# A change to a kernel

A Trainium2 kernel in raw Bass. Each change is traced through the code before it is run; then its result is given, and at the end why.

## The inputs

The reference program's inputs, by name, type and shape:

~~~text
x: float32 [2048, 512]
adj: float32 [2048, 2048]
L0_gnn_W_seq: float32 [512, 512]
L0_gnn_a1: float32 [32]
L0_gnn_a2: float32 [32]
L0_gnn_W_out: float32 [512, 512]
L0_gnn_b_out: float32 [512]
L0_ffn_gate: float32 [8, 512]
L0_ffn_corr_bias: float32 [8]
L0_ffn_w1: float32 [8, 256, 256]
L0_ffn_w2: float32 [8, 256, 256]
L0_ffn_fc1_w: float32 [256, 512]
L0_ffn_fc2_w: float32 [512, 256]
L0_ffn_up_w: float32 [2048, 512]
L0_ffn_down_w: float32 [512, 2048]
~~~

## The kernel

This version passes the check below. Parts that the changes do not touch are left out, as marked.

~~~python
from contextlib import ExitStack
import concourse.bass as bass
from concourse import mybir
f32 = mybir.dt.float32
f16 = mybir.dt.float16
f8 = mybir.dt.float8e4
f32r = mybir.dt.float32r
u8 = mybir.dt.uint8
u32 = mybir.dt.uint32
ALU = mybir.AluOpType
ACT = mybir.ActivationFunctionType
AX = mybir.AxisListType
P = 128
N = 2048
D = 512
H = 16
DH = D // H
T = N // P
# ... lines 19 to 22 left out
IC = 1024
IT = IC // P
NIC = N // IC
# ... lines 26 to 29 left out
E, LAT, INTER, SH = 8, 256, 256, 2048
TC = 512
NC_ = N // TC
TT = TC // P
KL, KI, FS = LAT // P, INTER // P, SH // P
EPS = 1e-5
ALPHA = 0.2
STEEP = 2.0 ** 60
ONE8, NEG8 = 56, 184
VTOP = 2.0 ** 14
def build(nc, x, adjT, w_seq, a1, a2, w_out, b_out, gateT, corr, w1T, w2T, fc1T, fc2T, upT, downT,
          ident_in, lower_in, out):
    s1_dram = nc.dram_tensor("s1_rows", (H, N), f32, kind="Internal").ap()
    x1_dram = nc.dram_tensor("x1_rows", (N, D), f32, kind="Internal").ap()
    w_dram = nc.dram_tensor("expert_weight_rows", (E, N), f32, kind="Internal").ap()
    ctx = ExitStack()
    with ctx:
        def sem(name):
            return ctx.enter_context(nc.semaphore(name))
        bank = [ctx.enter_context(nc.psum_tensor(f"bank{i}", [P, 512], f32)) for i in range(8)]
        SB0 = -(-nc.sbuf_base // 32) * 32
        def place(name, off, shape, dt=f32):
            return nc.alloc_sbuf_tensor_at(name, [P] + shape, dt, offset=SB0 + 4 * off)[:]
        WORDS = (nc.sbuf_usable_end - SB0) // 4
        O_ARENA = T * H * W1
        hid_t = place("hid", 0, [O_ARENA])
        arena = place("arena", O_ARENA, [WORDS - O_ARENA])
        def at(off, words, dt=f32):
            v = arena[:, off - O_ARENA:off - O_ARENA + words]
            return v if dt == f32 else v.bitcast(dt)
        O_ADJ, O_V, O_M, O_VS, O_VT, O_S1B, O_SUM = O_ARENA, 16640, 24832, 41216, 43328, 44384, 46432
        O_SMALL = O_SUM + 4 * IT * WD
        adj8 = at(O_ADJ, 8192, f8).rearrange("p (j i) -> p j i", j=T)
        adjw = at(O_ADJ, 8192, u32).rearrange("p (j i) -> p j i", j=T)
        x_sb = at(O_M, 8192).rearrange("p (t d) -> p t d", t=T)
        xnT = at(O_M + 8192, 8192).rearrange("p (k n) -> p k n", k=KD)
        m8 = at(O_M, 16384, f8).rearrange("p (b j i) -> p b j i", b=MB, j=T)
        mu8 = at(O_M, 16384, u8).rearrange("p (b j i) -> p b j i", b=MB, j=T)
        mw = at(O_M, 16384, u32).rearrange("p (b j i) -> p b j i", b=MB, j=T)
        adj_in = hid_t[:, 0:AB * N].rearrange("p (b i) -> p b i", b=AB)
        wseq_sb = hid_t[:, AB * N:AB * N + KD * D].rearrange("p (k n) -> p k n", k=KD)
# ... lines 71 to 76 stand in the diff
        sums = at(O_SUM, 2 * IT * WD).rearrange("p (b t c) -> p b t c", b=2, t=IT)
        scaled = at(O_SUM + 2 * IT * WD, 2 * IT * WD).rearrange("p (b t c) -> p b t c", b=2, t=IT)
        sT = at(O_SUM, N)[0:2 * H, :]
        top = [O_SMALL]
        def small(words, dt=f32):
            top[0] += words
# ... lines 83 to 89 stand in the diff
        bval = small(T * H).rearrange("p (t h) -> p t h", t=T)
        nval = small(T * H).rearrange("p (t h) -> p t h", t=T)
        zval = small(T * H).rearrange("p (t h) -> p t h", t=T)
        zneg = small(T * H).rearrange("p (t h) -> p t h", t=T)
        neg_s2 = small(H * T).rearrange("p (h t) -> p h t", h=H)
        step_bias = small(H * T).rearrange("p (h t) -> p h t", h=H)
        bias_now = small(2 * T).rearrange("p (b t) -> p b t", b=2)
        coef = small(H * T * 2).rearrange("p (h t c) -> p h t c", h=H, t=T)
        wa = small(KD * 2 * H).rearrange("p (k s) -> p k s", k=KD)
        a_sb = small(2 * DH).rearrange("p (s d) -> p s d", s=2)
        stat6 = small(T * 6).rearrange("p (t c) -> p t c", t=T)
        mv = small(T * 2).rearrange("p (t c) -> p t c", t=T)
        std = small(T)
        rstd = small(T)
        vmx = small(T)
        tops = small(H + 1)
        topr = small(H + 1)
        gfac = small(4)
        x_loaded = [sem(f"x_loaded{g}") for g in range(4)]
        adj_loaded = [sem(f"adj_loaded{g}") for g in range(AB)]
        consts_loaded, wseq_loaded = sem("consts_loaded"), sem("wseq_loaded")
        dve_step, act_step = sem("dve_step"), sem("act_step")
        wa_ready, var_ready, std_ready, xn_ready = sem("wa_ready"), sem("var_ready"), sem("std_ready"), sem("xn_ready")
        xt_in_psum, xt_copied, seq_in_psum, v_copied = sem("xt_in_psum"), sem("xt_copied"), sem("seq_in_psum"), sem("v_copied")
        s_in_psum = sem("s_in_psum")
# ... lines 115 to 121 stand in the diff
        DEG_BANK = [bank[0], bank[1], bank[7], bank[6]]
        def setup_loads(sp):
            for g in range(4):
                sp.dma_start(x_sb[:, 4 * g:4 * g + 4, :],
                             x[512 * g:512 * g + 512, :].rearrange("(t p) d -> p t d", p=P)
                             ).then_inc(x_loaded[g], 16)
            for g in range(4):
                sp.wait_ge(x_loaded[g], 16)
            for n in range(T):
                if n >= AB:
                    sp.wait_ge(adj_cast, n - AB + 1)
                sp.dma_start(adj_in[:, n % AB, :], adjT[n * P:(n + 1) * P, :]).then_inc(adj_loaded[n % AB], 16)
        def setup_act(act):
            act.dma_start(ident, ident_in[:, :]).then_inc(consts_loaded, 16)
            act.dma_start(a_sb[:, 0, :], a1[None, :].to_broadcast([P, DH])).then_inc(consts_loaded, 16)
            act.dma_start(a_sb[:, 1, :], a2[None, :].to_broadcast([P, DH])).then_inc(consts_loaded, 16)
            act.dma_start(wseq_sb, w_seq.rearrange("(k p) n -> p k n", p=P)).then_inc(wseq_loaded, 16)
            def copy_xt(g):
                for t in range(4 * g, 4 * g + 4):
                    act.wait_ge(xt_in_psum, t + 1)
                    nc.scalar.copy(xnT[:, :, t * P:(t + 1) * P],
                                   bank[t % 2][:, :].rearrange("p (k n) -> p k n", k=KD)).then_inc(xt_copied, 1)
            def copy_v(*tiles):
                for t in tiles:
                    act.wait_ge(seq_in_psum, t + 1)
                    nc.scalar.copy(v_sb[:, t, :], SEQ_BANK[t % 4][:, :]).then_inc(v_copied, 1)
            def root(g):
                act.wait_ge(var_ready, g + 1)
                nc.scalar.activation(std[:, 4 * g:4 * g + 4], std[:, 4 * g:4 * g + 4], ACT.Sqrt).then_inc(std_ready, 1)
            root(0)
            for g in range(4):
                copy_xt(g)
                if g == 0:
                    root(1)
                copy_v(g)
                if g < 2:
                    root(g + 2)
            for c in range(4):
                act.wait_ge(st_in_psum, c + 1)
                nc.scalar.copy(sT[:, c * 512:(c + 1) * 512], bank[4 + 3 * (c % 2)][0:2 * H, :]).then_inc(st_copied, 1)
            act.wait_ge(st_copied, 4)
            act.dma_start(s1_dram[:, :], sT[0:H, :]).then_inc(s1_stored, 16)
            act.wait_ge(expin_ready, 1)
            nc.scalar.activation(coef.rearrange("p h t c -> p t h c")[:, :, :, 0], zval, ACT.Exp)
            nc.scalar.activation(coef.rearrange("p h t c -> p t h c")[:, :, :, 1], zneg, ACT.Exp)
            nc.scalar.activation(bval, nval, ACT.Exp).then_inc(act_step, 1)
            act.wait_ge(act_step, 1)
            nc.scalar.activation(nval, nval, ACT.Exp, scale=ALPHA).then_inc(exp_ready, 1)
            act.wait_ge(s1_stored, 16)
            for k in range(2):
# ... lines 172 to 178 stand in the diff
                last = nc.gpsimd.tensor_tensor(wa_tmp[:, k].rearrange("p k h d -> p (k h) d"), wseq_sb.rearrange("p k (h d) -> p (k h) d", d=DH),
                                        a_sb[:, k:k + 1, :].to_broadcast([P, KD * H, DH]), ALU.mult)
            last.then_inc(wa_step, 1)
            half = DH // 2
            steps = 1
            rows = wa_tmp.rearrange("p s k h d -> p (s k h) d")
            while half > 1:
                pool.wait_ge(wa_step, steps)
                nc.gpsimd.tensor_tensor(rows[:, :, 0:half], rows[:, :, 0:half], rows[:, :, half:2 * half],
                                        ALU.add).then_inc(wa_step, 1)
                steps += 1
                half //= 2
            pool.wait_ge(wa_step, steps)
# ... lines 192 to 200 stand in the diff
                steps[0] += 1
                ins.then_inc(dve_step, 1)
                dve.wait_ge(dve_step, steps[0])
            def layer_norm(g):
                dve.wait_ge(x_loaded[g], 16)
                tiles = range(4 * g, 4 * g + 4)
                for t in tiles:
                    last = nc.vector.bn_stats(stat6[:, t, :], x_sb[:, t, :])
                step(last)
                for t in tiles:
                    last = nc.vector.bn_aggr(mv[:, t, :], stat6[:, t, :])
                step(last)
                nc.vector.tensor_scalar(std[:, 4 * g:4 * g + 4], mv[:, 4 * g:4 * g + 4, 1], EPS, None,
                                        ALU.add).then_inc(var_ready, 1)
                dve.wait_ge(std_ready, g + 1)
                step(nc.vector.reciprocal(rstd[:, 4 * g:4 * g + 4], std[:, 4 * g:4 * g + 4]))
                for t in tiles:
                    nc.vector.tensor_scalar(x_sb[:, t, :], x_sb[:, t, :], mv[:, t, 0:1], rstd[:, t:t + 1],
                                            ALU.subtract, ALU.mult).then_inc(xn_ready, 1)
            def cast_adjacency(*tiles):
                for t in tiles:
                    dve.wait_ge(adj_loaded[t % AB], 16 * (t // AB + 1))
                    nc.vector.tensor_scalar(adj8[:, t, :], adj_in[:, t % AB, :], -1.0, None, ALU.mult,
                                            saturate=False).then_inc(adj_cast, 1)
            def largest_v(*tiles):
                for t in tiles:
                    dve.wait_ge(v_copied, t + 1)
                    last = nc.vector.reduce_max(vmx[:, t:t + 1], v_sb[:, t, :], AX.X, apply_absolute_value=True)
                return last
            for g in range(4):
                layer_norm(g)
            cast_adjacency(0, 1, 2, 3, 4, 5)
            dve.wait_ge(s_in_psum, 1)
            nc.vector.tensor_copy(s_nat, bank[0][:, :].rearrange("p (t s) -> p t s", t=T)).then_inc(s_copied, 1)
            dve.wait_ge(s_copied, 1)
            nc.vector.reduce_max(tops[:, 0:H], s_nat[:, :, H:].rearrange("p t h -> p h t"), AX.X).then_inc(tops_ready, 1)
            nc.vector.tensor_scalar(neg_s2, s_nat[:, :, H:].rearrange("p t h -> p h t"), -1.0, None, ALU.mult)
            nc.vector.tensor_scalar(step_bias, s_nat[:, :, H:].rearrange("p t h -> p h t"), STEEP, None, ALU.mult)
            dve.wait_ge(topr_ready, 1)
            topb = topr[:, None, 0:H].to_broadcast([P, T, H])
            step(nc.vector.tensor_tensor(zval, s_nat[:, :, 0:H], topb, ALU.add))
# ... lines 242 to 246 left out
            def scale_columns():
                step(largest_v(14, 15))
                nc.vector.reduce_max(tops[:, H:H + 1], vmx, AX.X).then_inc(tops_ready, 1)
                dve.wait_ge(topr_ready, 2)
                step(nc.vector.tensor_scalar(gfac[:, 0:1], topr[:, H:H + 1], 1.0, None, ALU.max))
# ... lines 252 to 255 left out
                step(nc.vector.tensor_scalar(bval, bval, gfac[:, 2:3], None, ALU.mult))
                nc.vector.tensor_scalar(nval, nval, gfac[:, 3:4], None, ALU.mult).then_inc(bn_ready, 1)
            def apply_empty_rows(chunks):
                for c in chunks:
                    words = slice(c * P, (c + 1) * P)
                    dve.wait_ge(deg_in_psum, c + 1)
                    step(nc.vector.tensor_scalar(flag8[:, c * 512:(c + 1) * 512], DEG_BANK[c][:, :], 0.0, float(NEG8),
                                                 ALU.is_equal, ALU.mult))
                    step(nc.vector.tensor_tensor(adjw[:, :, words], adjw[:, :, words],
                                                 flagw[:, None, words].to_broadcast([P, T, P]), ALU.bitwise_or))
            return cast_adjacency, largest_v, scale_columns, apply_empty_rows
        def setup_pe(pe):
            def transpose(g):
                for t in range(4 * g, 4 * g + 4):
                    pe.wait_ge(xn_ready, t + 1)
                    if t >= 2:
                        pe.wait_ge(xt_copied, t - 1)
                    for k in range(KD):
                        last = nc.tensor.transpose(bank[t % 2][:, k * P:(k + 1) * P], x_sb[:, t, k * P:(k + 1) * P], ident)
                    last.then_inc(xt_in_psum, 1)
            def project(*tiles):
                for t in tiles:
                    pe.wait_ge(xt_copied, t + 1)
                    if t >= 4:
                        pe.wait_ge(v_copied, t - 3)
                    for k in range(KD):
                        last = nc.tensor.matmul(SEQ_BANK[t % 4][:, :], xnT[:, k, t * P:(t + 1) * P], wseq_sb[:, k, :],
                                                start=(k == 0), stop=(k == KD - 1))
                    last.then_inc(seq_in_psum, 1)
            def scores(c):
                pe.wait_ge(xt_copied, 4 * c + 4)
                if c >= 2:
                    pe.wait_ge(st_copied, c - 1)
                for k in range(KD):
                    last = nc.tensor.matmul(bank[4 + 3 * (c % 2)][0:2 * H, :], wa[:, k, :], xnT[:, k, c * 512:(c + 1) * 512],
                                            start=(k == 0), stop=(k == KD - 1))
# ... lines 292 to 301 stand in the diff
            project(0)
            transpose(1)
            project(1)
            transpose(2)
            project(2)
            transpose(3)
            project(3)
            pe.wait_ge(wa_ready, 1)
            for c in range(4):
                scores(c)
            pe.wait_ge(xt_copied, T)
            project(4)
            pe.wait_ge(st_copied, 4)
            for t in range(T):
                last = nc.tensor.transpose(bank[0][:, t * 2 * H:(t + 1) * 2 * H], sT[:, t * P:(t + 1) * P],
                                           ident[0:2 * H, 0:2 * H])
            last.then_inc(s_in_psum, 1)
# ... lines 319 to 325 stand in the diff
            pe.wait_ge(v_copied, T)
            degrees(3)
        x1 = hid_t.rearrange("p (t c) -> p t c", t=T)[:, :, 0:D]
        up_sb = place("up_sb", 8448, [KD, SH])
        down_sb = place("down_sb", 16640, [FS, D])
        xhl = [place("xt_high", 41216, [KD, N], f32r), place("xt_low", 33024, [KD, N], f32r)]
        wo_sb = place("wo_sb", 24832, [KD, D])
        xr = place("xr", 26880, [2, D])
        ident2 = place("ident2", 27904, [P])
        bout_sb = place("bout_sb", 28032, [D])
        corr_sb = place("corr_sb", 28544, [E])
        gate_sb = place("gate_sb", 28552, [KD, E])
        lower_sb = place("lower_sb", 28584, [E, E])
        hn = place("hn", 28928, [2, D])
        hT = place("hT", 24832, [2, 2, KD, P], f32r)
        wo_parts = place("wo_parts", 20736, [2, KD, D], f32r)
        bout_parts = place("bout_parts", 29952, [2, D], f32r)
        ones_r = place("ones_r", 28656, [P], f32r)
        pos = place("pos", 30976, [2, D])
        neg = place("neg", 32000, [2, D])
        top[0] = 49408
        def small_at(name, shape, dt=f32):
            words = 1
            for s in shape:
                words *= s
            top[0] += -(-words // 8) * 8
            assert top[0] <= WORDS
            return place(name, top[0] - -(-words // 8) * 8, shape, dt)
        xn2 = small_at("xn2", [2, D])
        gate_hl = small_at("gate_hl", [2, KD, E], f32r)
        rden = small_at("rden", [T, H])
        stat62 = small_at("stat62", [2, 6])
        mv2 = small_at("mv2", [T, 2])
        std2, rstd2 = small_at("std2", [T]), small_at("rstd2", [T])
        minus_half = small_at("minus_half", [1])
        enx = small_at("enx", [T, E])
        RT = 8
        score, sfc, chosen = (small_at(n, [RT, E]) for n in ("score", "sfc", "chosen"))
        gtop, gkeep = (small_at(n, [RT, 2]) for n in ("gtop", "gkeep"))
        gmax, gmin = (small_at(n, [RT, 2, 2]) for n in ("gmax", "gmin"))
# ... lines 366 to 370 left out
        WT_BANK = [bank[6], bank[6], bank[7], bank[6]]
        EARLY = 12
        LAGX, LAGG = 3, 5
        c2_loaded, wo_loaded, up_loaded, down_loaded = (sem(n) for n in ("c2_loaded", "wo_loaded", "up_loaded", "down_loaded"))
        xr_loaded = [sem("xr_loaded0"), sem("xr_loaded1")]
        half_ready = sem("half_ready")
        wo_high, wo_low, ht_low, x1_stored_late = sem("wo_high"), sem("wo_low"), sem("ht_low"), sem("x1_stored_late")
        rden_ready, hn_ready, ht_in_psum, ht_copied, y_in_psum, pos_ready, neg_step, e_ready = (sem(n) for n in (
            "rden_ready", "hn_ready", "ht_in_psum", "ht_copied", "y_in_psum", "pos_ready", "neg_step", "e_ready"))
        x1_ready, var2_ready, std2_ready, xn2_ready, xt2_in_psum, xth_copied, xtl_ready, gate_ready = (sem(n) for n in (
            "x1_ready", "var2_ready", "std2_ready", "xn2_ready", "xt2_in_psum", "xth_copied", "xtl_ready", "gate_ready"))
        gate_in_psum, enx_ready, w_ready, wt_in_psum, wt_copied, w_stored, d2, x1_stored = (sem(n) for n in (
# ... lines 383 to 385 left out
        prod_ready, hi_copied, lo_ready, vtmp_free = sem("prod_ready"), sem("hi_copied"), sem("lo_ready"), sem("vtmp_free")
        dve_compared, act_compared, own_masked = sem("dve_compared"), sem("act_compared"), sem("own_masked")
        m_ready, unit_in_psum, sums_ready, sums_free = sem("m_ready"), sem("unit_in_psum"), sem("sums_ready"), sem("sums_free")
        act_passed, pe_passed = sem("act_passed"), sem("pe_passed")
        bias_copied, scaled_step = sem("bias_copied"), sem("scaled_step")
        GROUPS = [(0, 3), (3, 3), (6, 2)]
        GROUP_OF = [(g, i - GROUPS[g][0]) for i in range(IT) for g in [min(i // 3, 2)]]
        with nc.Block() as block:
            @block.sync
            def _(sp):
                setup_loads(sp)
                def stage_s1(p, k):
                    sp.dma_start(s1b[:, k % 2, :],
                                 s1_dram[bass.ds(2 * p + k // 2, 1), (k % 2) * IC:(k % 2 + 1) * IC].to_broadcast([P, IC])
# ... lines 400 to 461 left out
            def _(dve):
# ... lines 463 to 469 left out
                def mask_own(p, k):
                    cols = slice((k % 2) * IC // 4, (k % 2 + 1) * IC // 4)
                    dve.wait_ge(dve_compared, 4 * p + k + 1)
                    nc.vector.tensor_tensor(mw[:, k, 0:DVE_J, :], mw[:, k, 0:DVE_J, :], adjw[:, 0:DVE_J, cols],
                                            ALU.bitwise_and).then_inc(own_masked, 1)
                def mask_acts(p, k):
                    cols = slice((k % 2) * IC // 4, (k % 2 + 1) * IC // 4)
                    dve.wait_ge(act_compared, 4 * p + k + 1)
                    dve.wait_ge(own_masked, 4 * p + k + 1)
                    nc.vector.tensor_tensor(mw[:, k, DVE_J:, :], mw[:, k, DVE_J:, :], adjw[:, DVE_J:, cols],
                                            ALU.bitwise_and).then_inc(m_ready, 1)
                def collect(p, k):
                    dve.wait_ge(sums_free, 4 * p + k + 1)
                    for g, (t0, n) in enumerate(GROUPS):
                        last = nc.vector.reduce_sum(
                            sums[:, k % 2, t0:t0 + n, :],
                            bank[3 * (k % 2) + g][:, 0:n * WV].rearrange("p (t s c) -> p t c s", t=n, s=2), AX.X)
                    last.then_inc(sums_ready, 1)
                def split_low():
# ... lines 489 to 492 left out
                    nc.vector.tensor_scalar(ones_r[0:1, :], ident2[0:1, :], 0.0, 1.0, ALU.mult, ALU.add).then_inc(wo_low, 1)
# ... lines 494 to 537 left out
            @block.gpsimd
            def _(pool):
                setup_pool(pool)
                def build(p, b):
                    h = 2 * p + b
                    pool.wait_ge(vtmp_free, 2 * p + b + 1)
                    vh = v_sb.rearrange("p t (h d) -> p t h d", h=H)[:, :, h, :]
                    for c, val in enumerate((bval, nval)):
                        nc.gpsimd.tensor_tensor(vtmp[:, :, c * W1:c * W1 + DH], vh,
                                                val[:, :, bass.ds(h, 1)].to_broadcast([P, T, DH]), ALU.mult)
                        last = nc.gpsimd.tensor_copy(vtmp[:, :, c * W1 + DH:(c + 1) * W1], val[:, :, bass.ds(h, 1)])
                    last.then_inc(prod_ready, 1)
                    pool.wait_ge(prod_ready, 2 * p + b + 1)
                    pool.wait_ge(hi_copied, 2 * p + b + 1)
                    nc.gpsimd.tensor_tensor(vs[:, b, :, WD:], vtmp, vs[:, b, :, 0:WD], ALU.subtract).then_inc(lo_ready, 1)
                    pool.wait_ge(lo_ready, 2 * p + b + 1)
                    pool.sem_inc(vtmp_free, 1)
                def combine(p, k):
                    h = 2 * p + k // 2
                    tiles = slice((k % 2) * IT, (k % 2 + 1) * IT)
                    pool.wait_ge(sums_ready, 4 * p + k + 3)
                    for c in range(2):
                        last = nc.gpsimd.tensor_tensor(
                            scaled[:, k % 2, :, c * W1:(c + 1) * W1], sums[:, k % 2, :, c * W1:(c + 1) * W1],
                            coef[:, h, tiles, c:c + 1].to_broadcast([P, IT, W1]), ALU.mult)
                    last.then_inc(scaled_step, 1)
                    pool.wait_ge(scaled_step, 4 * p + k + 1)
                    nc.gpsimd.tensor_tensor(hid[:, tiles, h, :], scaled[:, k % 2, :, 0:W1],
                                            scaled[:, k % 2, :, W1:], ALU.add).then_inc(sums_free, 1)
                def body(p, last):
                    for k in range(4):
                        if k % 2 and not last:
                            pool.wait_ge(unit_in_psum, 4 * p + k + 1)
                            build(p + 1, k // 2)
                        combine(p, k)
                pool.sem_inc(sums_free, 2)
                pool.sem_inc(vtmp_free, 1)
                pool.wait_ge(bn_ready, 1)
                build(0, 0)
                build(0, 1)
                with pool.Fori(0, PAIRS - 1) as p:
                    body(p, False)
                body(PAIRS - 1, True)
            @block.tensor
            def _(pe):
                setup_pe(pe)
                with pe.Fori(0, PAIRS) as p:
                    for k in range(4):
                        b = k // 2
                        if k % 2 == 0:
                            pe.wait_ge(lo_ready, 2 * p + b + 1)
                        pe.wait_ge(sums_ready, 4 * p + k + 1)
                        pe.wait_ge(m_ready, 4 * p + k + 1)
                        pe.sem_inc(pe_passed, 1)
                        for i in range(IT):
                            g, slot = GROUP_OF[i]
                            o = bank[3 * (k % 2) + g][:, slot * WV:(slot + 1) * WV]
                            od = o.rearrange("p (s c) -> p s c", s=2)[:, :, W1:WD]
                            for j in range(T):
                                last = nc.tensor.matmul(o, m8[:, k, j, i * P:(i + 1) * P], vs[:, b, j, :],
                                                        start=(j == 0), stop=(j == T - 1))
                                for ja in range(T if j == 0 else 0):
                                    nc.tensor.matmul(
                                        od, adj8[:, ja, (k % 2) * IC + i * P:(k % 2) * IC + (i + 1) * P],
                                        vs[:, b, ja, :].rearrange("p (s c) -> p s c", s=2)[:, :, W1:WD],
                                        start=False, stop=False, skip_group_check=True)
                        last.then_inc(unit_in_psum, 1)
        def project_sync(sp):
            def store(t):
                sp.wait_ge(x1_ready, t + 1)
                sp.dma_start(x1_dram[t * P:(t + 1) * P, :], x1[:, t, :]).then_inc(
                    x1_stored if t < EARLY else x1_stored_late, 16)
            for t in range(2, T):
                store(t - 2)
                sp.dma_start(xr[:, t % 2, :], x[t * P:(t + 1) * P, :]).then_inc(xr_loaded[t % 2], 16)
            sp.wait_ge(x1_stored, 16 * EARLY)
# ... lines 614 to 622 left out
        def project_act(act, prepare, unit):
            act.dma_start(up_sb, upT.rearrange("(k p) f -> p k f", p=P)).then_inc(up_loaded, 16)
            half = FS // 2
            act.dma_start(down_sb[:, 0:half, :], downT[0:half * P, :].rearrange("(f p) n -> p f n", p=P)).then_inc(down_loaded, 16)
            def copy_h(t):
# ... lines 628 to 630 left out
                nc.scalar.copy(hT[:, t % 2, 0, :, :],
                               bank[t % 2][:, :].rearrange("p (k n) -> p k n", k=KD)).then_inc(ht_copied, 1)
            def elu_parts(t):
# ... lines 634 to 636 left out
                nc.scalar.activation(neg[:, t % 2, :], bank[2 + t % 2][:, :], ACT.Relu, scale=-1.0).then_inc(neg_step, 1)
                nc.scalar.activation(pos[:, t % 2, :], bank[2 + t % 2][:, :], ACT.Relu).then_inc(pos_ready, 1)
                act.wait_ge(neg_step, t + 1)
                nc.scalar.activation(neg[:, t % 2, :], neg[:, t % 2, :], ACT.Exp, scale=-1.0).then_inc(e_ready, 1)
            def high_of_xt(t):
                act.wait_ge(xt2_in_psum, t + 1)
                nc.scalar.copy(xhl[0][:, :, t * P:(t + 1) * P],
                               bank[4 + t % 2][:, :].rearrange("p (k n) -> p k n", k=KD)).then_inc(xth_copied, 1)
            def exp_gate(g):
                act.wait_ge(gate_in_psum, RT * (g + 1))
                nc.scalar.activation(enx[:, RT * g:RT * g + RT, :],
                                     bank[6 + g][:, 0:RT * E].rearrange("p (t e) -> p t e", t=RT),
# ... lines 649 to 694 left out
        def project_dve(dve, prepare, unit):
# ... lines 696 to 700 left out
            def low_of_h(t):
                dve.wait_ge(ht_copied, t + 1)
                nc.vector.tensor_tensor(hT[:, t % 2, 1, :, :], bank[t % 2][:, :].rearrange("p (k n) -> p k n", k=KD),
# ... lines 704 to 709 left out
            def residual(t):
# ... lines 711 to 713 left out
                step(nc.vector.scalar_tensor_tensor(out=x1[:, t, :], in0=xr[:, t % 2, :], scalar=-1.0,
                                                    in1=pos[:, t % 2, :], op0=ALU.add, op1=ALU.add))
                dve.wait_ge(e_ready, t + 1)
                nc.vector.tensor_tensor(x1[:, t, :], x1[:, t, :], neg[:, t % 2, :], ALU.add).then_inc(x1_ready, 1)
# ... lines 718 to 726 left out
            def low_of_xt(t):
                dve.wait_ge(xth_copied, t + 1)
                cols = slice(t * P, (t + 1) * P)
                nc.vector.tensor_tensor(xhl[1][:, :, cols], bank[4 + t % 2][:, :].rearrange("p (k n) -> p k n", k=KD),
                                        xhl[0][:, :, cols].bitcast(f32), ALU.subtract).then_inc(xtl_ready, 1)
            def route_scores(g):
# ... lines 733 to 735 left out
                step(nc.vector.tensor_scalar(now, now, 1.0, None, ALU.add))
                step(nc.vector.reciprocal(score, now))
                step(tt(sfc, score, corr_sb[:, None, :].to_broadcast([P, RT, E]), ALU.add))
# ... lines 739 to 741 left out
                tt(gtop, gmax[:, :, :, 0], gmax[:, :, :, 1], ALU.add)
                step(tt(gmin, gmin, gmax, ALU.add))
# ... lines 744 to 748 left out
            def route_choice(g):
# ... lines 750 to 755 left out
                step(tt(pairs, pairs, larger, ALU.add))
                step(nc.vector.reduce_sum(chosen, pairs, AX.X))
            def route_weights(g):
# ... lines 759 to 762 left out
                step(nc.vector.tensor_scalar(wsum[:, 0, :], wsum[:, 0, :], 1e-20, None, ALU.add))
# ... lines 764 to 767 left out
            def spread(t):
                nc.vector.tensor_scalar(std2[:, t:t + 1], mv2[:, t, 1:2], EPS, None, ALU.add).then_inc(var2_ready, 1)
# ... lines 770 to 801 left out
        def project_pe(pe, up):
            def transpose_h(t):
# ... lines 804 to 806 left out
                for k in range(KD):
                    last = nc.tensor.transpose(bank[t % 2][:, k * P:(k + 1) * P], hn[:, t % 2, k * P:(k + 1) * P], ident2)
                last.then_inc(ht_in_psum, 1)
            def project(t):
# ... lines 811 to 813 left out
                for a in range(2):
                    nc.tensor.matmul(bank[2 + t % 2][:, :], ones_r[0:1, :], bout_parts[0:1, a, :], start=(a == 0), stop=False)
                terms = [(k, a, b) for k in range(KD) for a, b in ((0, 0), (0, 1), (1, 0))]
                for n, (k, a, b) in enumerate(terms):
                    last = nc.tensor.matmul(bank[2 + t % 2][:, :], hT[:, t % 2, a, k, :], wo_parts[:, b, k, :],
                                            start=False, stop=(n == len(terms) - 1))
                last.then_inc(y_in_psum, 1)
            def transpose_x(t):
# ... lines 822 to 824 left out
                for k in range(KD):
                    last = nc.tensor.transpose(bank[4 + t % 2][:, k * P:(k + 1) * P], xn2[:, t % 2, k * P:(k + 1) * P], ident2)
                last.then_inc(xt2_in_psum, 1)
            def gate(t):
                pe.wait_ge(xtl_ready, t + 1)
                terms = [(k, a, b) for k in range(KD) for a, b in ((0, 0), (0, 1), (1, 0))]
                for n, (k, a, b) in enumerate(terms):
                    last = nc.tensor.matmul(bank[6 + t // RT][:, t % RT * E:(t % RT + 1) * E], xhl[a][:, k, t * P:(t + 1) * P],
# ... lines 833 to 870 left out
        GEN = KL + FS + E * KI
        EXP0 = KL + FS
        NS = GEN - KL
# ... lines 874 to 884 left out
        acc = place("acc", 50432, [TT, D])
        rw = place("relu_weighted", 52480, [TC])
        assert 52480 + TC <= WORDS
        cb, ob = bank[2:4], bank[4:8]
        def up_bank(n):
            if n < KL:
                return bank[n]
            if n < EXP0:
                return bank[n % 4]
            return (bank[0], bank[1], bank[4], bank[5])[(n - EXP0) % 4]
        fc1_loaded, fc2_loaded, lat_ready, sp_passed = sem("fc1_loaded"), sem("fc2_loaded"), sem("lat_ready"), sem("sp_passed")
        ew_loaded = [sem(f"ew_loaded{i}") for i in range(EB)]
        wrow_loaded = [sem("wrow_loaded0"), sem("wrow_loaded1")]
        ea_ready, eb_ready = sem("expert_a_ready"), sem("expert_b_ready")
        a_high, a_ready, b_high, b_ready, up_in_psum, relu_ready, sq_ready, w_scaled, h_high, h_ready, down_done = (
            sem(n) for n in ("a_high", "a_ready", "b_high", "b_ready", "up_in_psum", "relu_ready", "sq_ready", "w_scaled",
                             "h_high", "h_ready", "down_done"))
        expert_used, comb_ready, y2_in_psum, acc_done = (sem(n) for n in ("expert_used", "comb_ready", "y2_in_psum", "acc_done"))
        x1_loaded = [sem(f"x1_loaded{t}") for t in range(TT)]
        stored = [sem(f"stored{t}") for t in range(TT)]
        def a_source(n):
            if n < KL:
                return fc1_sb[:, :, n * P:(n + 1) * P]
            if n < EXP0:
                return up_sb[:, :, (n - KL) * P:(n - KL + 1) * P]
            e, q = divmod(n - EXP0, KI)
            return ew[:, e % EB, 0, :].rearrange("p (k i) -> p k i", k=KL)[:, :, q * P:(q + 1) * P]
        def b_source(n):
            if n < EXP0:
                return down_sb[:, n - KL, :]
            e, q = divmod(n - EXP0, KI)
            return ew[:, e % EB, 1, q * LAT:(q + 1) * LAT]
        def expert_loaded(eng, c, n):
            if n >= EXP0 and (n - EXP0) % KI == 0:
                e = (n - EXP0) // KI
                eng.wait_ge(ew_loaded[e % EB], 32 * (E // EB) * c + 32 * (e // EB + 1))
        with nc.Block() as block:
            @block.sync
            def _(sp):
                project_sync(sp)
                sp.dma_start(fc2_sb, fc2T.rearrange("(k p) n -> p k n", p=P)).then_inc(fc2_loaded, 16)
                with sp.Fori(0, NC_) as c:
                    for t in range(TT):
                        sp.wait_ge(stored[t], 16 * c + 16)
                        sp.sem_inc(sp_passed, 1)
                        sp.dma_start(acc[:, t, :], x1_dram[bass.ds(c * TC + t * P, P), :]).then_inc(x1_loaded[t], 16)
                    for e in range(E):
# ... lines 932 to 938 left out
                        sp.dma_start(wrow[:, e % 2, :],
                                     w_dram[e:e + 1, bass.ds(c * TC, TC)].to_broadcast([P, TC])
                                     ).then_inc(wrow_loaded[e % 2], 16)
                    for t in range(TT):
                        sp.wait_ge(acc_done, 2 * TT * c + 3 * TT + t + 1)
                        sp.sem_inc(sp_passed, 1)
                        sp.dma_start(out[bass.ds(c * TC + t * P, P), :], acc[:, t, :]).then_inc(stored[t], 16)
                for t in range(TT):
                    sp.wait_ge(stored[t], 16 * (NC_ + 1))
            @block.scalar
            def _(act):
# ... lines 950 to 960 left out
                def high_h(c, n):
                    act.wait_ge(sq_ready, NS * c + n - KL + 1)
                    act.wait_ge(down_done, NS * c + n - KL + 1)
                    nc.scalar.copy(hhl[:, n % 2, 0, :], relu_sb[:, n % 2, :]).then_inc(h_high, 1)
                def unit(c, n, last=False):
# ... lines 966 to 968 left out
                    else:
                        act.wait_ge(h_ready, NS * c + n - KL + 1)
# ... lines 971 to 977 left out
                    if n >= KL:
                        m = n - KL
                        act.wait_ge(down_done, NS * c + m + 1)
                        src = b_source(n)
                        nc.scalar.copy(sb_[:, n % 2, 0, 0:src.shape[1]], src).then_inc(b_high, 1)
                def body(c, last):
# ... lines 984 to 986 left out
                    act.wait_ge(down_done, NS * c + NS + 2)
# ... lines 988 to 1001 left out
            def _(dve):
                dve.sem_inc(h_ready, 2)
                dve.sem_inc(expert_used, EB)
                dve.sem_inc(acc_done, 2 * TT)
                def low_a(n, count):
                    if n >= EXP0:
                        return
                    dve.wait_ge(a_high, count)
# ... lines 1010 to 1015 left out
                    low_a(1, 2)
                def low_h(c, n):
                    m = n - KL
                    dve.wait_ge(h_high, NS * c + m + 1)
                    nc.vector.tensor_tensor(hhl[:, n % 2, 1, :], relu_sb[:, n % 2, :], hhl[:, n % 2, 0, :].bitcast(f32),
                                            ALU.subtract).then_inc(h_ready, 1)
                    if n >= EXP0 and (n - EXP0) % KI == KI - 1:
                        dve.wait_ge(h_ready, NS * c + m + 3)
                        dve.wait_ge(eb_ready, E * KI * c + n - EXP0 + 1)
                        dve.sem_inc(expert_used, 1)
                def unit(c, n, last=False):
                    m = n - KL
                    r = relu_sb[:, n % 2, :]
                    dve.wait_ge(relu_ready, GEN * c + n + 1)
                    if n < KL:
                        nc.vector.tensor_tensor(lhl[:, 1, n, :], up_bank(n)[:, :], lhl[:, 0, n, :].bitcast(f32),
                                                ALU.subtract).then_inc(lat_ready, 1)
                    elif n < EXP0:
                        nc.vector.tensor_tensor(r, r, r, ALU.mult).then_inc(sq_ready, 1)
                        if n > KL:
                            low_h(c, n - 1)
                    else:
                        e, q = divmod(n - EXP0, KI)
                        if q == 0:
                            dve.wait_ge(wrow_loaded[e % 2], 16 * (E // 2) * c + 16 * (e // 2 + 1))
                        dve.wait_ge(sq_ready, NS * c + m)
                        nc.vector.tensor_tensor(rw, r, wrow[:, e % 2, :], ALU.mult).then_inc(w_scaled, 1)
                        low_h(c, n - 1)
                        dve.wait_ge(w_scaled, E * KI * c + n - EXP0 + 1)
                        nc.vector.tensor_tensor(r, r, rw, ALU.mult).then_inc(sq_ready, 1)
                    if n + 2 < GEN:
                        low_a(n + 2, GEN * c + n + 3)
                    elif not last:
                        low_a(n + 2 - GEN, GEN * c + n + 3)
                    if n >= KL:
                        if n < EXP0:
# ... lines 1052 to 1062 stand in the diff
                    low_h(c, GEN - 1)
                    if not last:
                        for n in range(KL):
                            unit(c + 1, n)
                    for t in range(TT):
                        dve.wait_ge(y2_in_psum, TT * c + t + 1)
                        dve.wait_ge(acc_done, 2 * TT * c + 2 * TT + t + 1)
                        nc.vector.tensor_tensor(acc[:, t, :], ob[t][:, :], acc[:, t, :], ALU.add).then_inc(acc_done, 1)
                project_dve(dve, prepare, unit)
                dve.wait_ge(x1_stored_late, 16 * (T - EARLY))
                with dve.Fori(0, NC_ - 1) as c:
                    body(c, False)
                body(NC_ - 1, True)
            @block.gpsimd
            def _(pool):
                project_pool(pool)
                for t in range(TT):
                    pool.sem_inc(stored[t], 16)
                with pool.Fori(0, NC_) as c:
                    for n in range(EXP0 - 2, GEN):
                        if n + 2 < GEN:
                            pool.wait_ge(a_high, GEN * c + n + 3)
                            src = a_source(n + 2)
                            nc.gpsimd.tensor_tensor(sa[:, n % 2, 1, 0:KL, :], src, sa[:, n % 2, 0, 0:KL, :].bitcast(f32),
                                                    ALU.subtract).then_inc(ea_ready, 1)
                        if n >= EXP0:
                            pool.wait_ge(b_high, NS * c + n - KL + 1)
                            nc.gpsimd.tensor_tensor(sb_[:, n % 2, 1, 0:LAT], b_source(n), sb_[:, n % 2, 0, 0:LAT].bitcast(f32),
                                                    ALU.subtract).then_inc(eb_ready, 1)
            @block.tensor
            def _(pe):
                TERMS = ((0, 0), (0, 1), (1, 0))
                pe.sem_inc(down_done, 2)
                def up(c, n, first=False):
                    if n in (EXP0, EXP0 + 1):
                        pe.wait_ge(relu_ready, GEN * c + n - 1)
                    elif n in (EXP0 + 2, EXP0 + 3):
                        pe.wait_ge(acc_done, 2 * TT * c + 2 * TT + n - EXP0 - 1)
# ... lines 1101 to 1104 left out
                    if n == EXP0:
                        pe.wait_ge(lat_ready, KL * c + KL)
                    if n < EXP0:
                        pe.wait_ge(a_ready, EXP0 * c + n + 1)
                    else:
                        pe.wait_ge(ea_ready, E * KI * c + n - EXP0 + 1)
                    kk = KD if n < EXP0 else KL
                    mm = [(k, a, b) for k in range(kk) for a, b in TERMS]
                    for i, (k, a, b) in enumerate(mm):
                        if n >= EXP0:
# ... lines 1115 to 1117 left out
                        else:
                            rhs = xhl[b][:, k, bass.ds(c * TC, TC)]
# ... lines 1120 to 1122 left out
                def down(c, n):
                    m = n - KL
                    if m == 0:
                        pe.wait_ge(acc_done, 2 * TT * c + 2 * TT)
                    pe.wait_ge(h_ready, NS * c + m + 3)
                    if n < EXP0:
                        pe.wait_ge(b_ready, FS * c + m + 1)
                    else:
                        pe.wait_ge(eb_ready, E * KI * c + n - EXP0 + 1)
                    if n < EXP0:
                        for t in range(TT):
                            for a, b in TERMS:
                                last = nc.tensor.matmul(ob[t][:, :], hhl[:, n % 2, a, t * P:(t + 1) * P], sb_[:, n % 2, b, :],
                                                        start=(m == 0 and (a, b) == TERMS[0]),
                                                        stop=(n == EXP0 - 1 and (a, b) == TERMS[-1]))
                    else:
                        for l in range(KL):
                            for a, b in TERMS:
                                last = nc.tensor.matmul(cb[l][:, :], sb_[:, n % 2, a, l * P:(l + 1) * P], hhl[:, n % 2, b, :],
                                                        start=(n == EXP0 and (a, b) == TERMS[0]),
                                                        stop=(n == GEN - 1 and (a, b) == TERMS[-1]))
                    last.then_inc(down_done, 1)
                def body(c, last):
# ... lines 1146 to 1153 left out
                    for t in range(TT):
                        for l in range(KL):
                            mm = nc.tensor.matmul(ob[t][:, :], comb_sb[:, l, t * P:(t + 1) * P], fc2_sb[:, l, :],
# ... lines 1157 to 1168 left out
def kernel(**inputs):
# ... lines 1170 to 1173 left out
    data = {
# ... lines 1175 to 1190 left out
        "lower": np.tril(np.ones((E, E), np.float32), -1).reshape(-1),
# ... lines 1192 to 1198 left out
    args.append(nc.dram_tensor("out_0", (N, D), f32, kind="ExternalOutput").ap())
# ... lines 1200 to 1202 left out
~~~

## The check

Each version is built for the chip and then run in the instruction-level simulator with its race detector on. The run must end, and the outputs must be finite and agree with the reference within bounds. A version can fail by a data race, a semaphore race, a deadlock, NaN or inf, wrong values, a read of memory that it has not written, or a refusal by the build. The simulator fills memory that was never written with NaN and refuses most reads of bytes that still belong to an earlier tile. The race detector takes semaphore waits and drains, with what follows from them, as order. Queue order serves between TensorE's matmuls and transposes, except in the row-tile case below; on another engine it does not order a compute instruction's write after an earlier compute instruction's read, whatever the distance. It also counts as data races, when nothing orders them, two engines on one PSUM bank and 32-partition quadrant, reads included; two matmuls from different row tiles of one tiling mode into one bank and quadrant; and two Pool instructions in which different Q7 cores both read or both write the same 16 partitions, the cores being counted from each operand's start partition. A wait on an engine's compute instruction covers its earlier compute instructions. Most reads of SBUF or PSUM bytes last written under another tensor's name are refused, padding included.

## Change 1, to the kernel above

~~~diff
--- before.py
+++ after.py
@@ -71,6 +71,7 @@
         hid = hid_t.rearrange("p (t h c) -> p t h c", t=T, h=H)
         v_sb = at(O_V, T * D).rearrange("p (t d) -> p t d", t=T)
         vs = at(O_VS, 2112, f16).rearrange("p (b j c) -> p b j c", b=2, j=T)
+        count = at(O_VS, N)
         wa_tmp = at(O_VS, 2 * KD * D).rearrange("p (s k h d) -> p s k h d", s=2, k=KD, h=H)
         vtmp = at(O_VT, 1056).rearrange("p (j c) -> p j c", j=T)
         s1b = at(O_S1B, 2048).rearrange("p (b i) -> p b i", b=NIC)
@@ -83,7 +84,7 @@
             assert top[0] <= WORDS
             return at(top[0] - words, words, dt)
         ident = small(P)
-        ones16 = small(P // 2, f16)
+        ones = small(P)
         flag8 = small(N // 4, u8)
         flagw = flag8.bitcast(u32)
         s_nat = small(T * 2 * H).rearrange("p (t s) -> p t s", t=T)
@@ -115,7 +116,7 @@
         s_copied, st_in_psum, st_copied, s1_stored = sem("s_copied"), sem("st_in_psum"), sem("st_copied"), sem("s1_stored")
         tops_ready, topr_ready, expin_ready, exp_ready = sem("tops_ready"), sem("topr_ready"), sem("expin_ready"), sem("exp_ready")
         s1_staged = [sem("s1_staged_lo"), sem("s1_staged_hi")]
-        bn_ready = sem("bn_ready")
+        bn_ready, counted = sem("bn_ready"), sem("counted")
         ones_ready, deg_in_psum = sem("ones_ready"), sem("deg_in_psum")
         adj_cast, wa_step = sem("adj_cast"), sem("wa_step")
         SEQ_BANK = [bank[2], bank[3], bank[5], bank[6]]
@@ -172,7 +173,11 @@
                 act.dma_start(s1b[:, k, :], s1_dram[0:1, k * IC:(k + 1) * IC].to_broadcast([P, IC])).then_inc(s1_staged[k], 16)
             return copy_v
         def setup_pool(pool):
-            nc.gpsimd.memset(ones16, 1.0).then_inc(ones_ready, 1)
+            nc.gpsimd.memset(ones, 1.0).then_inc(ones_ready, 1)
+            def largest(n):
+                cols = (slice(0, H), slice(H, H + 1))[n]
+                pool.wait_ge(tops_ready, n + 1)
+                nc.gpsimd.partition_all_reduce(topr[:, cols], tops[:, cols], P, bass.bass_isa.ReduceOp.max).then_inc(topr_ready, 1)
             pool.wait_ge(wseq_loaded, 16)
             pool.wait_ge(consts_loaded, 48)
             for k in range(2):
@@ -192,9 +197,15 @@
             for k in range(2):
                 last = nc.gpsimd.tensor_tensor(wa[:, :, k * H:(k + 1) * H], wa_tmp[:, k, :, :, 0], wa_tmp[:, k, :, :, 1], ALU.add)
             last.then_inc(wa_ready, 1)
-            for n, cols in enumerate((slice(0, H), slice(H, H + 1))):
-                pool.wait_ge(tops_ready, n + 1)
-                nc.gpsimd.partition_all_reduce(topr[:, cols], tops[:, cols], P, bass.bass_isa.ReduceOp.max).then_inc(topr_ready, 1)
+            pool.wait_ge(wa_ready, 1)
+            for t in range(1, T):
+                pool.wait_ge(adj_cast, t + 1)
+                if t > 1:
+                    pool.wait_ge(counted, t - 1)
+                nc.gpsimd.tensor_tensor(count, adj8[:, 0, :] if t == 1 else count, adj8[:, t, :], ALU.add).then_inc(counted, 1)
+                if t == 5:
+                    largest(0)
+            largest(1)
         def setup_dve(dve):
             steps = [0]
             def step(ins):
@@ -292,10 +303,8 @@
                 last.then_inc(st_in_psum, 1)
             def degrees(*chunks):
                 for c in chunks:
-                    for j in range(T):
-                        last = nc.tensor.matmul(DEG_BANK[c][:, :], ones16, adj8[:, j, c * 512:(c + 1) * 512],
-                                                start=(j == 0), stop=(j == T - 1))
-                    last.then_inc(deg_in_psum, 1)
+                    nc.tensor.matmul(DEG_BANK[c][:, :], ones, count[:, c * 512:(c + 1) * 512],
+                                     start=True, stop=True).then_inc(deg_in_psum, 1)
             pe.wait_ge(consts_loaded, 48)
             transpose(0)
             pe.wait_ge(wseq_loaded, 16)
@@ -319,7 +328,7 @@
             project(5, 6, 7, 8, 9, 10, 11, 12, 13)
             pe.wait_ge(s_copied, 1)
             pe.wait_ge(ones_ready, 1)
-            pe.wait_ge(adj_cast, T)
+            pe.wait_ge(counted, T - 1)
             degrees(0, 1)
             project(14, 15)
             degrees(2)
@@ -1052,11 +1061,12 @@
                             dve.wait_ge(b_high, NS * c + m + 1)
                             nc.vector.tensor_tensor(sb_[:, n % 2, 1, :], b_source(n), sb_[:, n % 2, 0, :].bitcast(f32),
                                                     ALU.subtract).then_inc(b_ready, 1)
-                    if n == EXP0:
-                        dve.wait_ge(down_done, NS * c + FS + 2)
-                        for t in range(TT):
-                            dve.wait_ge(x1_loaded[t], 16 * c + 16)
-                            nc.vector.tensor_tensor(acc[:, t, :], ob[t][:, :], acc[:, t, :], ALU.add).then_inc(acc_done, 1)
+                    if EXP0 <= n < EXP0 + TT:
+                        t = n - EXP0
+                        if t == 0:
+                            dve.wait_ge(down_done, NS * c + FS + 2)
+                        dve.wait_ge(x1_loaded[t], 16 * c + 16)
+                        nc.vector.tensor_tensor(acc[:, t, :], ob[t][:, :], acc[:, t, :], ALU.add).then_inc(acc_done, 1)
                 def body(c, last):
                     for n in range(KL, GEN):
                         unit(c, n, last)
~~~

### Trace

1. Hunks in order.
- H1: new f32 view `count = at(O_VS, N)`, arena words 41216..43263. It overlaps `wa_tmp` (2·4·512 = 4096 words, 41216..45311) and `vs` (41216..43327).
- H2: `ones16` (64 words, f16) becomes `ones` (128 words, f32); later `small` buffers move up 64 words.
- H3: new semaphore `counted`.
- H4: Pool memsets `ones`; helper `largest(n)` holds the `partition_all_reduce`.
- H5: Pool waits `wa_ready`, adds the 16 `adj8` tiles into `count` in 15 adds, `largest(0)` after t = 5, `largest(1)` at the end.
- H6: `degrees` becomes one matmul `ones` × `count` chunk per `DEG_BANK[c]`.
- H7: PE waits `counted >= 15` instead of `adj_cast >= 16`.
- H8: the four DVE adds of `ob[t]` into `acc` are spread over units n = EXP0..EXP0+3.

2. H2, space. Growth is 256 bytes per partition. `O_SMALL` = 46432 + 4·8·66 = 48544 with WD = 66 (from `vtmp` 1056/16). The smalls add 128+128+512+512+1024+512+32+512+128+64+96+32+48+34+4 = 3766 words, ending at 52310. The passing code asserts `52480 + TC <= WORDS`, so WORDS ≥ 52992; 209240 bytes against at least 211968. It fits.

3. H1/H5, first write of `count` over `wa_tmp`. The last readers are the two adds into `wa`, `last.then_inc(wa_ready, 1)`. The new `pool.wait_ge(wa_ready, 1)` precedes the first add. All views are slices of `arena`, so no other tensor name is involved. At t = 1 the inputs are `adj8[:, 0, :]` and `adj8[:, 1, :]`, so old bytes are not read.

4. H5, the loop. t = 1 waits `adj_cast >= 2` and raises `counted` to 1. t = 2 waits `adj_cast >= 3`, `counted >= 1`. t = 8 waits 9 and 7. t = 15 waits 16 and 14, leaving `counted` = 15 = T − 1, which H7 waits for. All operands start at partition 0, so each core stays on its own partitions. The fp8 inputs on Pool are new; whether the builder takes mixed f32 and fp8 inputs there, the Trainium skill does not say. Values are 0 or −1 sums down to −16, then −2048 after the matmul, exact in fp32, so `is_equal 0.0` keeps its meaning.

5. Can `largest(0)` deadlock? It follows t = 5, needing `adj_cast >= 6`. DVE runs `cast_adjacency(0, 1, 2, 3, 4, 5)` before `wait_ge(s_in_psum, 1)`, `tops_ready` = 1, then `wait_ge(topr_ready, 1)`. `s_in_psum` needs only `wa_ready`, given before the loop. No cycle.

6. Can `largest(1)` deadlock? It needs all 16 casts, then `tops_ready >= 2`. `scale_columns` raises `tops_ready` after `largest_v(14, 15)` and blocks on `topr_ready >= 2`. `project(14, 15)` on PE now follows `counted >= 15`. In the passing code it followed `adj_cast >= T`, so DVE had to issue all casts before `largest_v(14, 15)`; otherwise that code would hang. Pool finishes its adds from those casts, PE proceeds, `tops_ready` reaches 2. The DVE call order itself is left out.

7. `count` against `vs`: who rewrites words 41216..43263, and after what? PE reads chunk c in `degrees(c)`. `degrees(0, 1)` precede `project(14, 15)`. `bn_ready` follows `largest_v(15)`, which waits `v_copied >= 16`, which follows `seq_in_psum >= 16`. A wait on that matmul covers the earlier PE ones, so reads of chunks 0 and 1 are ordered before `bn_ready`. `degrees(2)` is issued after `project(14, 15)`, and `degrees(3)` after `pe.wait_ge(v_copied, T)`. Neither is covered by `seq_in_psum`; their only signal is `deg_in_psum` 3 and 4.

8. Which `vs` bytes fall on chunks 2 and 3? `vs` is 4224 f16 = 2·16·132, so 66 words per j and 1056 words per b. Chunk 2 is words 1024..1535 of the region, chunk 3 is 1536..2047. b = 0, j = 15 covers 990..1055, its low half `WD:` 1023..1055, which overlaps chunk 2. b = 1 covers 1056..2111, overlapping both chunks.

9. Pool's write there: `nc.gpsimd.tensor_tensor(vs[:, b, :, WD:], vtmp, vs[:, b, :, 0:WD], ALU.subtract)`. Its waits in `build(0, 0)`: `bn_ready >= 1`, `vtmp_free >= 1` (Pool's own increment), `prod_ready >= 1`, `hi_copied >= 1`. `bn_ready` comes from `scale_columns`, whose printed waits on other engines are `v_copied` and `topr_ready`. `deg_in_psum` is waited on only in `apply_empty_rows`, on DVE. It would reach Pool only if `apply_empty_rows` for chunks 2 and 3 stood before `scale_columns`, or before the producer of `hi_copied`. Those lines are left out. The passing code needed no such order, because `degrees` read only `adj8`, and the change adds no wait on `deg_in_psum` for Pool or for the high-half writer. On the printed lines, the `vs` writes of `build(0, 0)` and `build(0, 1)` are unordered with the PE reads of `count[:, 1024:2048]`: a write-after-read race.

10. The removed `adj_cast >= T` on PE, and `adjw` rewrites. `counted >= 15` follows `adj_cast >= 16`, so PE keeps that order. `apply_empty_rows` ORs into `adjw` after `deg_in_psum >= c + 1`, which follows `counted >= 15`, so Pool's reads of `adj8` have completed.

11. H6 banks and legality: output [128, 512] fp32, one bank, `start=True`; both operands f32 in SBUF. The bank waits around `degrees` are unchanged.

12. H8 with KL = 2, FS = 16, EXP0 = 18, TT = 4, c = 0. `acc_done` starts at 8; adds at n = 18..21 raise it to 9..12. PE `up(20)` writes `bank[4]` = `ob[0]` after `acc_done >= 8 + 2 − 1 = 9`; `up(21)` writes `bank[5]` after 10. Those are the adds of t = 0 and 1, in units 18 and 19, which need `relu_ready` for 18 and 19 only. Unit 20 needs `up(20)`, which needs the add in unit 18. No cycle. Adds t = 2, 3 read banks 6 and 7, which `up_bank` does not use for experts. The final adds wait `acc_done >= 8 + t + 1`, met; the count per chunk stays 8. `down_done >= 18` at t = 0 stands ahead of the later adds on DVE. The fc2 matmuls onto `ob` come after the last unit's `h_ready`, which follows these adds on DVE.

13. Weighing. Space, deadlock and H8 close. A refusal of the fp8 Pool operands is possible but rests on nothing printed. The standing fault is steps 7 to 9: `count` shares bytes with `vs`, and `degrees(2)` and `degrees(3)` read it with no printed order before the first `vs` writes. The detector judges by waits, not timing, so it should report this unless the unseen DVE order places the `deg_in_psum` waits ahead of `bn_ready`. The forecast is a data race.

Verdict before the run: it fails with a data race (chance of passing: 36 in 100).

### Result

The version failed with a data race.

~~~text
RaceCondition: Single-core race (core 0)
WRITE(arena_50) without proper synchronization with prior op READ(arena_50) which is PE instruction #163, but this WRITE is only synchronized with PE instructions through #162.
Prior Instruction I-1461 :  PE Matmult out=[dt.float32@bank7_set:[[512, 128], [1, 512]]] in=[dt.float32@arena_50_set+33792:[[44766, 128], [1, 512]], dt.float32@arena_50_set+40224:[[44766, 128], [1, 128]]] start_tensor_calc=True stop_tensor_calc=True tile_size=(128, 128) tile_position=(0, 0)  update:S[deg_in_psum]++1
Current Instruction I-1001 :  PL TensorTensor wait:S[hi_copied]>=1 out=[dt.float16@arena_50_set+65602:[[89532, 128], [132, 16], [1, 66]]] in=[dt.float32@arena_50_set+34880:[[44766, 128], [1, 1056]], dt.float16@arena_50_set+65536:[[89532, 128], [132, 16], [1, 66]]] op=AluOpType.subtract  update:S[lo_ready]++1
~~~

## Trying a fix

Steps 7 to 9 found it: PE #163 is `degrees(2)`, reading `count` from arena word 33792 into bank7; Pool's `vs` write, f16 65602, waits only `hi_copied`. Pool needs `deg_in_psum >= 4` before `build(0, 0)`, which also holds `prod_ready` back, thus likely the high-half writer.

~~~diff
--- before.py
+++ after.py
@@ -583,4 +583,5 @@
                 pool.sem_inc(vtmp_free, 1)
                 pool.wait_ge(bn_ready, 1)
+                pool.wait_ge(deg_in_psum, 4)
                 build(0, 0)
                 build(0, 1)
~~~

All four `degrees` matmuls now end before any write to `vs`; `degrees(3)` is covered with `degrees(2)`. PE reaches the count of 4 from `counted` and `v_copied`, neither of which needs `build`, so no cycle appears, and nothing raises `deg_in_psum` further. Space is unchanged. What remains is a fault hidden behind this one, in the spread `acc` adds, the moved small buffers or left-out lines; a pass is the likelier outcome. Chance of passing: 85 in 100.

The patched version passed the check.

The run confirms the cure in the simulator; the patched version was not run on a chip. The wait gives up overlap of the first `vtmp` products with the last `degrees` matmuls, and keeps the whole change. "waits only `hi_copied`" is false: Pool had also waited for `bn_ready`, `vtmp_free` and `prod_ready`. That "any write to `vs`" is covered rests on the left-out high-half writer, a guess marked likely. The spread `acc` adds were not run alone.

## Why change 1 failed

The rule comes from the message: a write needs a wait that covers the earlier read on another engine, and being ordered behind an older instruction of that engine is not enough. Before the change, `degrees` read `ones16` and `adj8`, which `build` does not write, so no such wait was needed.

The Trainium skill, "Trainium Architecture — The Big Picture", calls unsynchronised access to the same memory a real hazard. On a chip, a late matmul would sum overwritten counts and could set wrong empty-row flags; whether the timing ever falls that way is not run.

The trace in hindsight. Steps 7 to 9 decided it.

False: step 5, "`s_in_psum` needs only `wa_ready`"; PE also waits for `xt_copied` 16, `v_copied` 1 and `st_copied` 4, though `wa_ready` is its one wait on Pool. Step 9, "`degrees` read only `adj8`"; it also read `ones16`.

Step 6 inferred the left-out order of the casts from the pass of the kernel before the change. Step 9 and the fc2 sentence of step 12 rested on left-out lines. The message shows that no unseen wait on `deg_in_psum` 3 reaches Pool first. The build accepted the fp8 Pool operands of step 4. The patched version keeps them and the spread `acc` adds, and its wait also orders the `build(0, 1)` overlap.

To carry over. When a change places a new scratch view over bytes that a later phase reuses, list every reader and writer of the view and check that the next writer's wait chain covers the last compute instruction among them on each engine, and every DMA among them. Of PE's own work, a wait on a PE matmul or transpose covers only that one and the ones issued before it.
